# A change to a kernel

A Trainium2 kernel in Tile. Each change is traced through the code before it is run; then its result is given, and at the end why.

## The inputs

From the reference program:

~~~python
kernel_name = 'mk_cond_resid_d4_seqx_r4_9d0153'
~~~

The reference program's inputs, by name, type and shape:

~~~text
x: float32 [32, 64, 1024]
itok_B_78_3631: int32 [32]
itok_B_0_15: int32 [32]
itok_B_1_14: int32 [32]
itok_B_2_6: int32 [32]
L0_cond_log_dt: float32 [64]
L0_cond_C: float32 [64, 64, 2]
L0_cond_log_A_real: float32 [64, 64]
L0_cond_A_imag: float32 [64, 64]
L0_cond_D: float32 [64]
L1_cond_weight: float32 [16, 1024, 1024]
L2_cond_weight: float32 [16, 1024, 1024]
L3_cond_W_gate: float32 [2752, 1024]
L3_cond_W_up: float32 [2752, 1024]
L3_cond_W_down: float32 [1024, 2752]
L3_cond_A_gate: float32 [1, 16, 16, 1024]
L3_cond_B_gate: float32 [1, 16, 2752, 16]
L3_cond_A_up: float32 [1, 16, 16, 1024]
L3_cond_B_up: float32 [1, 16, 2752, 16]
L3_cond_A_down: float32 [1, 16, 16, 2752]
L3_cond_B_down: float32 [1, 16, 1024, 16]
~~~

## The kernel

This version passes the check below. Parts that the changes do not touch are left out, as marked.

~~~python
import math
from contextlib import ExitStack
import concourse.bass as bass
import concourse.tile as tile
from concourse import mybir
from concourse._compat import with_exitstack
F32 = mybir.dt.float32
I32 = mybir.dt.int32
AF = mybir.ActivationFunctionType
ALU = mybir.AluOpType
PE = mybir.EngineType.PE
SP = mybir.EngineType.SP
POOL = mybir.EngineType.Pool
P = 128
B, H, L = 32, 64, 1024
NS = 64
KT = L // P
NCK = 4
BC = B // NCK
TC = BC * H
F = 2752
FM = F // (2 * P)
FH = FM * P
REST = P // 2
BLOCKS = ((0, FM // 2), (FM // 2, FM))
MB = FM // 2
EARLY = 16
FIRST_LOADS = 8
ROTATING = 9
HA = 4
SEG = 3
TH = TC // 2
KH = KT // 2
R = 16
S = 32
NE = 16
NPIECE = 2 * BC
STEPS = 5
AT_GATED, AT_DOWN = 4, 5
GROUPS = (4, 4, 8, 8, 8, 8, 8, 8, 8)
HG = max(GROUPS)
LQ = 32
KROW = P + L
TWO_PI = 2.0 * math.pi
MAGIC = 1.5 * 2.0**23
# ... lines 46 to 50 left out
PI_IN = 3.1415925
CO_LVAL = 0
CO_SEL = CO_LVAL + 2 * LQ
CO_HALF = CO_SEL + LQ
CO_SGN = CO_HALF + 1
CO_POS = CO_SGN + 1
CO_R = CO_POS + KT
CO_OFF = CO_R + 1
CO_BM = CO_OFF + FM + 1
CO_N = CO_BM + 2 * H
@with_exitstack
def kernel_body(
# ... lines 63 to 79 left out
    bgu: bass.AP,
    bd: bass.AP,
    wr: bass.AP,
    wd_rest: bass.AP,
    out: bass.AP,
):
    nc = tc.nc
    cpool = ctx.enter_context(tc.tile_pool(name="cpool", bufs=1))
    xpool = ctx.enter_context(tc.tile_pool(name="xpool", bufs=2))
    wpool = ctx.enter_context(tc.tile_pool(name="wpool", bufs=ROTATING))
    psum = ctx.enter_context(
        tc.tile_pool(name="psum", bufs=8, space=bass.MemoryType.PSUM)
    )
    dpool = ctx.enter_context(
        tc.tile_pool(name="dpool", bufs=1, space=bass.MemoryType.DRAM)
    )
    def ps_tile(name):
        return psum.tile([P, 512], F32, tag="ps", name=name)
    cst = cpool.tile([P, CO_N], F32, tag="cst", name="cst")
    bmask = cst[:, CO_BM : CO_BM + 2 * H]
    def x_tile(c):
        return xpool.tile([P, KT, TC], F32, tag="x", name=f"x{c}")
    ctx.enter_context(tc.manual_schedule(engines={PE}))
# ... lines 103 to 105 left out
    epool = first.enter_context(tc.tile_pool(name="epool", bufs=1, side="right"))
    early = [epool.tile([P, L], F32, tag=f"e{i}", name=f"early{i}") for i in range(EARLY)]
# ... lines 108 to 111 left out
    cd = dpool.tile([NCK - 1, P, H // HA, HA * KT * BC], F32, tag="cd", name="cd")
    ids_sb = cpool.tile([1, 3 * B], I32, tag="ids", name="ids_sb")
    nc.sync.dma_start(ids_sb, ids)
    loads = []
    def layers(c):
        for b in range(c * BC, (c + 1) * BC + 1):
            if b < (c + 1) * BC:
                yield 0, b
            if b > c * BC:
                yield 1, b - 1
    def adapter_id(layer, b, last):
        with ExitStack() as after:
            if len(last) > 3:
                after.enter_context(tc.issue_after(last[-4]))
            return nc.values_load(
                ids_sb[0:1, layer * B + b : layer * B + b + 1],
                engines=[SP],
                min_val=0,
                max_val=NE - 1,
            )
    def load_weight(e, layer, b, kt, own):
        name = f"wa{layer}_{b}_{kt}"
        wt = early.pop(0) if own else wpool.tile([P, L], F32, tag="w", name=name)
        w = (w1, w2)[layer]
        load = nc.sync.dma_start(wt, w[bass.ds(e, 1), kt].rearrange("e p f -> p (e f)"))
        return wt, load.ins
    own = {3 * i + 2 for i in range(len(early))}
    held = {}
    def first_weights():
        rotating = [k for k in range(3 * len(early)) if k not in own][:ROTATING]
        last, at_ = [], None
        for k in sorted([*own, *rotating]):
            layer, b = list(layers(0))[k // KT]
            if at_ != k // KT:
                at_, e = k // KT, adapter_id(layer, b, last)
                last.append(None)
            held[k], last[-1] = load_weight(e, layer, b, k % KT, k in own)
            yield
# ... lines 150 to 164 left out
    before = first_weights()
    def fetch(ha):
        for _ in range(FIRST_LOADS if ha == 0 else 1):
            next(before, None)
    convolution(tc, cst, consts, xt, xf, ssm, lens, xs[0], cd, ps_tile, fetch)
    for _ in before:
        pass
    came = {}
    last_add = []
    def bring(c, quarters):
        if quarters[0] == 0:
            xs.append(x_tile(c))
            with tc.issue_after(done_first[0]):
                nc.sync.dma_start(xs[c], xt[:, c])
        n = H // HA // 4
        for q in quarters:
            t = wpool.tile([P, n * HA, KT * BC], F32, tag="w", name=f"cv{c}_{q}")
            with tc.issue_after(done_first[0]):
                nc.sync.dma_start(
                    t.rearrange("p i k -> p (i k)"),
                    cd[c - 1, :, q * n : (q + 1) * n].rearrange("p g e -> p (g e)"),
                )
            came[q] = t
    def take(c, quarters):
        n = H // 4
        for q in quarters:
            xv = xs[c].rearrange("p k (b h) -> p (k b) h", h=H)[:, :, q * n : (q + 1) * n]
            with tc.issue_after(last_add[-1]):
                nc.vector.tensor_add(xv, xv, came.pop(q).rearrange("p i k -> p k i"))
    il = cpool.tile([P, 3 * NCK], I32, tag="il", name="il")
    nc.sync.dma_start(il, ids_lora)
    rowf = cpool.tile([P, 3 * NCK], F32, tag="rowf", name="rowf")
# ... lines 197 to 199 left out
    rows_half = cpool.tile([P, NCK, 2], I32, tag="rowh", name="rows_half")
    nc.vector.tensor_copy(rows_half.rearrange("p c t -> p (c t)"), rowf[:, NCK:])
    rows = cpool.tile([P, NCK, FM + 1], I32, tag="rows", name="rows")
# ... lines 203 to 210 left out
    ypool = ctx.enter_context(tc.tile_pool(name="ypool", bufs=2, reuse_waits="tile"))
    def adapter(layer, b):
        c, lo = b // BC, (b % BC) * H
# ... lines 214 to 226 left out
        y = ypool.tile([P, 512], F32, tag="y", name=f"y{layer}_{b}")
# ... lines 228 to 230 left out
    def adapters(c):
        for layer, b in layers(c):
            yield adapter(layer, b)
    for _ in adapters(0):
# ... lines 235 to 237 left out
    hpool = ctx.enter_context(tc.tile_pool(name="hpool", bufs=1, reuse_waits="tile"))
    gpool = ctx.enter_context(tc.tile_pool(name="gpool", bufs=2, reuse_waits="tile"))
    def gather(t, table, at_):
        nc.gpsimd.indirect_dma_start(
            out=t,
            out_offset=None,
            in_=table,
            in_offset=bass.IndirectOffsetOnAxis(ap=at_, axis=0),
        )
    def b_rows(c, piece):
        t = gpool.tile([P, 4, P], F32, tag="bgu", name=f"bgu_{c}_{piece}")
        gather(t.rearrange("p g f -> p (g f)"), bgu, rows[:, c, piece : piece + 1])
        return t
    apool = ctx.enter_context(
        tc.tile_pool(name="apool", bufs=MB, side="right", reuse_waits="tile")
    )
    cols = []
    def columns(table, c, n, name):
        raw = gpool.tile([P, BC, n, R], F32, tag="raw", name=f"raw_{name}", bufs=1)
        for b in range(BC):
            with ExitStack() as after:
                if len(cols) > 3:
                    after.enter_context(tc.issue_after(cols[-4]))
                e = nc.values_load(
                    ids_sb[0:1, 2 * B + c * BC + b : 2 * B + c * BC + b + 1],
                    engines=[POOL],
                    min_val=0,
                    max_val=NE - 1,
                )
            load = nc.gpsimd.dma_start(
                raw[:, b], table[bass.ds(e, 1)].rearrange("e p n r -> (e p) n r")
            )
            cols.append(load.ins)
        t = gpool.tile([P, n, BC, R], F32, tag="at", name=f"at_{name}", bufs=1)
        nc.scalar.copy(t, raw.rearrange("p b n r -> p n b r"))
        return t.rearrange("p n b r -> p n (b r)")
    FIRST, SECOND = slice(0, P // 2), slice(P // 2, P)
    tms = {}
    for name in "gu":
        tms[name] = hpool.tile([P, 2 * H], F32, tag=f"tm_{name}", name=f"tm_{name}")
    rest1 = hpool.tile([P, TC], F32, tag="rest1", name="rest1")
    rest2 = hpool.tile([P, 2, TH], F32, tag="rest2", name="rest2")
    def pair(j):
        return slice(2 * R * j, 2 * R * (j + 1))
    def low_rank(at, n, x_of, name):
        ps = ps_tile(f"pl_{name}")[:, : 2 * H]
        for i in range(n):
            x_i = x_of(i)
            for j in range(BC // 2):
                nc.tensor.matmul(
                    ps[pair(j)],
                    at[:, i, pair(j)],
                    x_i[:, 2 * H * j : 2 * H * (j + 1)],
                    start=(i == 0),
                    stop=(i == n - 1),
                )
        return ps
    def low_rank_down(at, acts, name, last):
        v = gpool.tile([P, 2 * H], F32, tag="tv", name=f"tv_{name}", bufs=2)
        ps = low_rank(at, len(acts), lambda i: acts[i], name)
        nc.vector.tensor_mul(v, ps, bmask)
        if last is not None:
            nc.vector.tensor_add(v, v, last)
            for j in range(BC // 2):
                t = rest2[pair(j % 2), j // 2, 2 * H * (j % 2) :][:, : 2 * H]
                nc.vector.tensor_copy(t, v[pair(j)])
        return v
    def expand(bt, name, groups):
        banks = [ps_tile(f"pe{j}_{name}") for j in range(BC // 2)]
        n = max(at_ for _, at_ in groups) + 1
        for g, (table, at_) in enumerate(groups):
            for j, ps in enumerate(banks):
                nc.tensor.matmul(
                    ps[:, at_ * 2 * H : (at_ + 1) * 2 * H],
                    bt[pair(j), g],
                    tms[table][pair(j)],
                    start=(g == 0),
                    stop=True,
                    skip_group_check=True,
                )
        lt = gpool.tile([P, 4, TC], F32, tag="lt", name=f"lt_{name}", bufs=1)
        for j, ps in enumerate(banks):
            nc.scalar.copy(
                lt[:, :n, 2 * H * j : 2 * H * (j + 1)],
                ps[:, : n * 2 * H].rearrange("p (i t) -> p i t", i=n),
            )
        return lt
    def stationary(w, n, name):
        s = gpool.tile([P, 3, KH, P], F32, tag="s", name=f"s_{name}")
        a11, a12, a21, a22 = (w[i][:, k, :n, :] for i in (0, 1) for k in (0, 1))
        s1, s2, s4 = (s[:, i, :n, :] for i in range(3))
        nc.vector.tensor_add(s1, a21, a22)
        nc.vector.tensor_sub(s2, s1, a11)
        nc.vector.tensor_sub(a21, a11, a21)
        nc.vector.tensor_sub(s4, a12, s2)
        return a11, a12, s4, a22, s1, s2, a21
    def moving(b11, b12, b21, b22, t1, t2, t3, t4):
        nc.vector.tensor_sub(t1, b12, b11)
        nc.vector.tensor_sub(t2, b22, t1)
        nc.vector.tensor_sub(t3, b22, b12)
        nc.vector.tensor_sub(t4, b21, t2)
        return b11, b21, b22, t4, t1, t2, t3
    def gated(c, m, xb, between):
        lt = expand(b_rows(c, m), f"{c}_{m}", (("g", 0), ("g", 1), ("u", 2), ("u", 3)))
        lt = lt.rearrange("p (g i) t -> p g i t", g=2)
        cs = []
        for g, w in enumerate((wg, wu)):
            name = f"{c}_{m}_{g}"
            wt = []
            for i in (0, 1):
                t = wpool.tile([P, 2, KH, P], F32, tag="w", name=f"wf{i}_{name}")
                nc.sync.dma_start(t.rearrange("p k s f -> p (k s f)"), w[i, m])
                wt.append(t)
            ws = stationary(wt, KH, name)
            def product(ps, j, start):
                for kt in range(KH):
                    nc.tensor.matmul(
                        ps,
                        ws[j][:, kt, :],
                        xb[j][:, kt, :],
                        start=start and kt == 0,
                        stop=kt == KH - 1,
                        skip_group_check=True,
                    )
            pa, pb, pc = (ps_tile(f"pf{i}_{name}")[:, :TH] for i in range(3))
            cq = gpool.tile([P, 4, TH], F32, tag=f"c{g}", name=f"c_{name}", bufs=1)
            u = gpool.tile([P, TH], F32, tag="u", name=f"u_{name}")
            product(pa, 0, True)
            nc.scalar.copy(u, pa)
            product(pb, 5, True)
            nc.scalar.copy(cq[:, 3], pb)
            nc.vector.tensor_add(u, cq[:, 3], u)
            product(pc, 6, True)
            nc.vector.tensor_add(cq[:, 3], pc, u)
            product(pb, 4, True)
            nc.vector.tensor_add(cq[:, 3], pb, cq[:, 3])
            product(pa, 1, False)
            nc.scalar.copy(cq[:, 0], pa)
            product(pb, 2, False)
            nc.vector.tensor_add(cq[:, 1], pb, u)
            product(pc, 3, False)
            nc.vector.tensor_add(cq[:, 2], pc, u)
            cf = cq.rearrange("p q t -> p (q t)")
            done = nc.vector.tensor_add(cf, cf, lt[:, g].rearrange("p i t -> p (i t)"))
            last_add.append(done.ins)
            cs.append(cq)
            between(2 * m + g)
        act = apool.tile([P, 2, TC], F32, tag="act", name=f"act_{c}_{m}")
        a = act.rearrange("p i (t n) -> p (i t) n", t=2)
        nc.scalar.activation(a, cs[0], AF.Sigmoid)
        nc.vector.tensor_mul(a, a, cs[0])
        nc.vector.tensor_mul(a, a, cs[1])
        return act
    def rest(c):
        bt = b_rows(c, FM)
        for i in range(3):
            wt = wpool.tile([P, KT, P], F32, tag="w", name=f"wr{i}_{c}")
            nc.sync.dma_start(wt.rearrange("p k f -> p (k f)"), wr[i])
            if i == 2:
                lt = expand(bt, f"{c}_rest", (("g", 0), ("u", 1), ("u", 2), ("g", 2)))
                nc.vector.tensor_add(cs[0], pss[0], lt[:, 0])
                nc.vector.tensor_add(cs[1], pss[1], lt[:, 1])
                nc.scalar.activation(rest1, cs[0], AF.Sigmoid)
                nc.vector.tensor_mul(rest1, rest1, cs[0])
                nc.vector.tensor_mul(rest1, rest1, cs[1])
            elif i == 0:
                pss = []
                cr = gpool.tile([P, 3, KH, P], F32, tag="s", name=f"cr_{c}")
                cs = [cr[:, j].rearrange("p k f -> p (k f)") for j in range(3)]
            ps = ps_tile(f"pr{i}_{c}")
            for kt in range(KT):
                nc.tensor.matmul(
                    ps,
                    wt[:, kt, :],
                    xs[c][:, kt, :],
                    start=(kt == 0),
                    stop=(kt == KT - 1),
                )
            pss.append(ps)
        v, up = cs[2], cs[0]
        nc.vector.tensor_add(v, pss[2], lt[:, 2])
        nc.scalar.copy(up[SECOND], v[FIRST])
        a = rest2.rearrange("p i t -> p (i t)")
        nc.gpsimd.memset(a[FIRST], 0.0)
        nc.scalar.activation(a[SECOND], v[SECOND], AF.Sigmoid)
        nc.vector.tensor_mul(a[SECOND], a[SECOND], v[SECOND])
        nc.vector.tensor_mul(a[SECOND], a[SECOND], up[SECOND])
    def prepare(c, name):
        x_c = xs[c]
        at = columns(ag if name == "g" else au, c, KT, f"{name}_{c}")
        ps = low_rank(at, KT, lambda i: x_c[:, i, :], f"{name}_{c}")
        nc.vector.tensor_mul(tms[name], ps, bmask)
        if name == "g":
            return None
        xq = [
            x_c[:, k * KH : (k + 1) * KH, t * TH : (t + 1) * TH]
            for k in (0, 1)
            for t in (0, 1)
        ]
        xd = hpool.tile([P, 7, KH, TH], F32, tag="xd", name=f"xd_{c}")
        for i, q in enumerate((0, 2, 3)):
            nc.scalar.copy(xd[:, 4 + i], xq[q])
        xb = moving(*xq, *(xd[:, i] for i in range(4)))
        return (xd[:, 4], xd[:, 5], xd[:, 6], *xb[3:])
    def ffn(c, xb, others):
# ... lines 443 to 445 left out
        def other(share, of=(2 * FM - STEPS) * AT_GATED + (2 * KH - 3) * AT_DOWN):
            due[0] += share * NPIECE
            while due[1] * of < due[0]:
                next(others, None)
                due[1] += 1
        def between(i):
            if i < STEPS:
                if c + 1 < NCK:
                    if i in (2, 4):
                        take(c + 1, (i - 2, i - 1))
                    if i in (0, 2):
                        bring(c + 1, (i, i + 1))
            else:
                other(AT_GATED)
        rest(c)
        tv = None
        for block, (m0, m1) in enumerate(BLOCKS):
            last = m1 == FM
            n = 2 * MB + (0 if last else 2)
            at = columns(ad[:, block, :, :n], c, n, f"d{block}_{c}")
            acts = []
            for m in range(m0, m1):
                acts.append(gated(c, m, xb, between))
            ins = [act[:, i, :] for i in (0, 1) for act in acts]
            if last:
                wl = gpool.tile([P, 2, 2, L // 2], F32, tag="wl", name=f"wl_{c}", bufs=1)
# ... lines 472 to 477 left out
            else:
                ins += [rest1, rest2.rearrange("p i t -> p (i t)")]
            ab = []
            for i, act in enumerate(acts):
                t3 = apool.tile([P, 4, TH], F32, tag="actd", name=f"actd_{c}_{m0 + i}")
                q = [act[:, h, t * TH : (t + 1) * TH] for h in (0, 1) for t in (0, 1)]
                ab.append(moving(*q, *(t3[:, j] for j in range(4))))
            for h in range(KH):
# ... lines 486 to 493 left out
                for s0 in range(m0, m1, SEG):
                    nt = min(SEG, m1 - s0)
                    end = s0 + nt == m1
                    more = int(end and not last)
                    at_ = s0 + block
                    wt = []
                    for i in (0, 1):
                        t = wpool.tile([P, 2, KH, P], F32, tag="w", name=f"wd{i}_{name}_{s0}")
# ... lines 502 to 510 left out
                    elif end:
                        w = [[wl[:, t, i, h * P : (h + 1) * P] for i in (0, 1)] for t in (0, 1)]
                        tails = {1: (w[0][0], 0), 3: (w[0][1], 0), 4: (w[1][1], 1), 2: (w[1][0], 1)}
                    ws = stationary(wt, nt, f"{name}_{s0}")
                    for j in (0, 5, 6, 4, 1, 3, 2):
                        if end and j in tails:
                            w, t = tails[j]
                            a = rest2[:, t] if last else rest1[:, t * TH : (t + 1) * TH]
                            nc.tensor.matmul(
                                pss[j], w, a, start=False, stop=False, skip_group_check=True
                            )
                        for i in range(nt):
                            m = s0 + i
                            nc.tensor.matmul(
                                pss[j],
                                ws[j][:, i, :],
                                ab[m - m0][j],
                                start=(m == m0 and home[j] % 2 == 0),
                                stop=(m == m1 - 1),
                                skip_group_check=True,
                            )
                    if h == 0 and s0 == m0:
                        tv = low_rank_down(at, ins, f"d{block}_{c}", tv if last else None)
                u = gpool.tile([P, 3, TH], F32, tag="uo", name=f"uo_{name}", bufs=1)
# ... lines 535 to 555 left out
                if not last or h < KH - 3:
# ... lines 557 to 559 left out
    xb = prepare(0, "u")
    for c in range(NCK):
        xb = ffn(c, xb, adapters(c + 1) if c + 1 < NCK else iter(()))
def convolution(tc, cst, consts, xt, xf, ssm, lens, x0, cd, ps_tile, fetch):
    nc = tc.nc
    with ExitStack() as ctx:
        s1 = ctx.enter_context(tc.tile_pool(name="s1", bufs=1))
        s2 = ctx.enter_context(tc.tile_pool(name="s2", bufs=2))
        s3 = ctx.enter_context(tc.tile_pool(name="s3", bufs=3))
        dram = ctx.enter_context(
            tc.tile_pool(name="kdram", bufs=1, space=bass.MemoryType.DRAM)
        )
        par = s1.tile([P, 6, H], F32, tag="par", name="par")
        nc.sync.dma_start(par, ssm)
        nc.sync.dma_start(cst, consts)
        ln = s1.tile([P, B], I32, tag="len", name="ln")
# ... lines 576 to 579 left out
        def small():
            n_small[0] += 1
            return s1.tile([P, H], F32, tag=f"sm{n_small[0]}", name=f"sm{n_small[0]}")
        def col(i):
            return cst[:, i : i + 1]
        def tt(o, a, b, op):
            nc.vector.tensor_tensor(o, a, b, op)
            return o
        def reduced(theta, k):
            nc.vector.tensor_scalar(k, theta, 1.0 / TWO_PI, MAGIC, ALU.mult, ALU.add)
            nc.vector.tensor_scalar(k, k, MAGIC, None, ALU.subtract)
            for part in (C1, C2, C3):
                nc.vector.scalar_tensor_tensor(theta, k, -part, theta, ALU.mult, ALU.add)
            nc.vector.tensor_scalar(theta, theta, PI_IN, -PI_IN, ALU.min, ALU.max)
            return theta
        def cosine(o, r, k):
            nc.scalar.activation(k, r, AF.Abs)
            nc.scalar.activation(o, k, AF.Sin, scale=-1.0, bias=col(CO_HALF))
        def exponential(v):
            n = v.shape[1]
            def new(name, dtype=F32):
                return s1.tile([P, n], dtype, tag=f"ex{name}", name=f"ex{name}")
# ... lines 602 to 618 left out
        def big(g, tag, pool, pairs):
            n = GROUPS[g]
            t = pool.tile([P, (1 + pairs) * HG * LQ], F32, tag=f"b{tag}", name=f"b{tag}{g}")
            if pairs:
                return t[:, : 2 * n * LQ].rearrange("p (i h l) -> p i h l", i=2, h=n)
            return t[:, : n * LQ].rearrange("p (h l) -> p h l", h=n)
        def over_l(g, ap):
            h0, n = sum(GROUPS[:g]), GROUPS[g]
            return ap[:, h0 : h0 + n].unsqueeze(2).to_broadcast([P, n, LQ])
        def powers(g, v, pool, tag):
            o = big(g, tag, pool, True)
            for i in range(2):
                at_ = cst[:, CO_LVAL + i * LQ : CO_LVAL + (i + 1) * LQ]
                at_ = at_.unsqueeze(1).to_broadcast([P, GROUPS[g], LQ])
                nc.gpsimd.tensor_tensor(o[:, i], over_l(g, v), at_, ALU.mult)
            return o
        sized, made = [], []
        def sizes(g):
            rho = powers(g, x, s2, "rho")
            done = nc.scalar.activation(rho, rho, AF.Exp)
            sized.append(done.ins)
            return rho
# ... lines 641 to 689 left out
        kps = dram.tile([H, KROW], F32, tag="kp", name="kp")
        zero = s1.tile([H, P], F32, tag="zero", name="zero")
        nc.gpsimd.memset(zero, 0.0)
        nc.gpsimd.dma_start(kps[:, :P], zero)
        def kernels(g):
# ... lines 695 to 728 left out
            ks = s2.tile([LQ, HG, LQ], F32, tag="ks", name=f"ks{g}")
# ... lines 730 to 735 left out
        def convolve(kp, row, ha, between):
            uf = s3.tile([P, HA, KT, B], F32, tag="uf", name=f"uf{ha}", bufs=2)
            nc.sync.dma_start(uf, xf[:, ha : ha + HA])
            fetch(ha)
            tmp = s2.tile([P, HA, KT * B], F32, tag="tmp", name=f"tmp{ha}")
            for i in range(0, HA, 2):
                hk = s3.tile([P, 2, L], F32, tag="hk", name=f"hk{ha + i}")
# ... lines 743 to 773 left out
            co = s1.tile([P, NCK - 1, HA * KT, BC], F32, tag="co", name=f"co{ha}")
# ... lines 775 to 781 left out
        lnf = s1.tile([P, B], F32, tag="lnf", name="lnf")
        mask = s1.tile([P, KT, B], F32, tag="mask", name="mask")
# ... lines 784 to 792 left out
        for g, n in enumerate(GROUPS):
            h0 = sum(GROUPS[:g])
            def more():
                if len(ready) < min(g + 3, len(GROUPS)):
                    ready.append(kernels(len(ready)))
# ... lines 798 to 813 left out
def _layouts(np, v):
# ... lines 815 to 818 left out
    def states(a):
        return np.concatenate([a.T, a.T])
# ... lines 821 to 830 left out
        axis=1,
    )
    def adapters(w):
        w = w.reshape(NE, KT, 4, S, KT, P)
        return w.transpose(0, 4, 5, 2, 1, 3).reshape(NE, KT, P, L)
    def halves(w, axis):
        w = np.moveaxis(w, axis, 0)
        return w[: 2 * FH].reshape(2, FM, P, -1), w[2 * FH :]
    def hidden(w):
        w, left = halves(w, 0)
        w = w.reshape(2, FM, P, KT, P).transpose(0, 1, 4, 3, 2).reshape(2, FM, P, L)
        left = left.reshape(-1, KT, P).transpose(2, 1, 0)
        return w, left[:, :, :P], left[:, :, P:]
    wg, wg1, wg2 = hidden(v["L3_cond_W_gate"])
    wu, wu1, wu2 = hidden(v["L3_cond_W_up"])
    wr = np.stack([wg1, wu1, np.concatenate([wu2, wg2], axis=2)])
    wd, left = halves(v["L3_cond_W_down"], 1)
    wd = wd.reshape(2, FM, P, 2, KH, P).transpose(3, 4, 2, 0, 1, 5)
    left1 = np.zeros((2, KH, P, 2, 1, P), np.float32)
    left1[:, :, :, 0, 0] = left[:P].reshape(P, 2, KH, P).transpose(1, 2, 0, 3)
    wd = np.concatenate([wd[..., :MB, :], left1, wd[..., MB:, :]], axis=4)
    def a_columns(a):
        return a[0].reshape(NE, R, KT, P).transpose(0, 3, 2, 1)
    ag, au = a_columns(v["L3_cond_A_gate"]), a_columns(v["L3_cond_A_up"])
    a, left = halves(v["L3_cond_A_down"][0].reshape(NE * R, F), 1)
    a = a.reshape(2, 2, MB, P, NE, R).transpose(4, 1, 3, 0, 2, 5)
    ad = np.zeros((NE, 2, P, 2 * MB + 2, R), np.float32)
    ad[:, :, :, : 2 * MB] = a.reshape(NE, 2, P, 2 * MB, R)
    left = left.reshape(P + REST, NE, R).transpose(1, 0, 2)
    ad[:, 0, :, 2 * MB] = left[:, :P]
    ad[:, 0, REST:, 2 * MB + 1] = left[:, P:]
    def b_rows(b):
        b, left = halves(b[0].transpose(1, 0, 2).reshape(F, NE * R), 0)
        return b.transpose(1, 3, 0, 2), left.T
    (bg, bg_left), (bu, bu_left) = b_rows(v["L3_cond_B_gate"]), b_rows(v["L3_cond_B_up"])
    bgu = np.zeros((FM + 1, NE * R, 4, P), np.float32)
    bgu[:FM] = np.concatenate([bg, bu], axis=2)
# ... lines 868 to 875 left out
    arrays = {
# ... lines 877 to 893 left out
        "wr": wr.reshape(3, P, L),
# ... lines 895 to 897 left out
def kernel(**inputs):
# ... lines 899 to 903 left out
    args = [
        nc.dram_tensor(
# ... lines 906 to 909 left out
    out = nc.dram_tensor("out_y", (NCK, KT, P, TC), F32, kind="ExternalOutput").ap()
# ... lines 911 to 919 left out
~~~

## The check

Each version is built for the chip and then run in the instruction-level simulator with its race detector on. The run must end, and the outputs must be finite and agree with the reference within bounds. A version can fail by a data race, a semaphore race, a deadlock, NaN or inf, wrong values, a read of memory that it has not written, or a refusal by the build. The simulator fills memory that was never written with NaN and refuses most reads of bytes that still belong to an earlier tile. Tile gives a tile its slot at its first write; tiles of one tag take their slots in the order in which the code first writes them, while other ready work may be reordered; a deadlock over slots is found when the kernel is built.

## Change 1, to the kernel above

~~~diff
--- before.py
+++ after.py
@@ -22,21 +22,24 @@
 FM = F // (2 * P)
 FH = FM * P
 REST = P // 2
-BLOCKS = ((0, FM // 2), (FM // 2, FM))
-MB = FM // 2
+BLOCKS = ((0, 2), (2, 6), (6, FM))
+MB = 4
+MG = 2
+NG = FM // MG
 EARLY = 16
 FIRST_LOADS = 8
 ROTATING = 9
 HA = 4
-SEG = 3
+SEG = (2, 4, 2)
 TH = TC // 2
 KH = KT // 2
+TQ, KQ = TH // 2, KH // 2
+QP = KQ * P
 R = 16
 S = 32
 NE = 16
 NPIECE = 2 * BC
-STEPS = 5
-AT_GATED, AT_DOWN = 4, 5
+AT_GATED, AT_DOWN = 3, 5
 GROUPS = (4, 4, 8, 8, 8, 8, 8, 8, 8)
 HG = max(GROUPS)
 LQ = 32
@@ -79,6 +82,7 @@
     ad: bass.AP,
     bgu: bass.AP,
     bd: bass.AP,
+    wq: bass.AP,
     wr: bass.AP,
     wd_rest: bass.AP,
     out: bass.AP,
@@ -249,11 +253,18 @@
         gather(t.rearrange("p g f -> p (g f)"), bgu, rows[:, c, piece : piece + 1])
         return t
     apool = ctx.enter_context(
-        tc.tile_pool(name="apool", bufs=MB, side="right", reuse_waits="tile")
+        tc.tile_pool(name="apool", bufs=MB // MG, side="right", reuse_waits="tile")
     )
+    phase = ExitStack()
+    ctx.enter_context(phase)
+    qpool = [phase.enter_context(
+        tc.tile_pool(name="qpool", bufs=1, side="right", reuse_waits="tile")
+    )]
+    sums = [dpool.tile([7, P, 4 * QP], F32, tag=f"sums{i}", name=f"sums{i}") for i in range(2 * NG)]
+    parts = [dpool.tile([4, P, 3 * QP], F32, tag=f"parts{i}", name=f"parts{i}") for i in range(2 * NG)]
     cols = []
-    def columns(table, c, n, name):
-        raw = gpool.tile([P, BC, n, R], F32, tag="raw", name=f"raw_{name}", bufs=1)
+    def columns(table, c, n, name, tag):
+        raw = gpool.tile([P, BC, n, R], F32, tag=tag, name=f"raw_{name}", bufs=1)
         for b in range(BC):
             with ExitStack() as after:
                 if len(cols) > 3:
@@ -292,12 +303,13 @@
                     stop=(i == n - 1),
                 )
         return ps
-    def low_rank_down(at, acts, name, last):
+    def low_rank_down(at, acts, name, tv, last):
         v = gpool.tile([P, 2 * H], F32, tag="tv", name=f"tv_{name}", bufs=2)
         ps = low_rank(at, len(acts), lambda i: acts[i], name)
         nc.vector.tensor_mul(v, ps, bmask)
-        if last is not None:
-            nc.vector.tensor_add(v, v, last)
+        if tv is not None:
+            nc.vector.tensor_add(v, v, tv)
+        if last:
             for j in range(BC // 2):
                 t = rest2[pair(j % 2), j // 2, 2 * H * (j % 2) :][:, : 2 * H]
                 nc.vector.tensor_copy(t, v[pair(j)])
@@ -322,33 +334,73 @@
                 ps[:, : n * 2 * H].rearrange("p (i t) -> p i t", i=n),
             )
         return lt
-    def stationary(w, n, name):
-        s = gpool.tile([P, 3, KH, P], F32, tag="s", name=f"s_{name}")
+    def sides(a11, a12, a21, a22, s1, s2, s3, s4):
+        nc.vector.tensor_add(s1, a21, a22)
+        nc.vector.tensor_sub(s2, s1, a11)
+        nc.vector.tensor_sub(s3, a11, a21)
+        nc.vector.tensor_sub(s4, a12, s2)
+        return a11, a12, s4, a22, s1, s2, s3
+    def stationary(w, n, s):
         a11, a12, a21, a22 = (w[i][:, k, :n, :] for i in (0, 1) for k in (0, 1))
         s1, s2, s4 = (s[:, i, :n, :] for i in range(3))
-        nc.vector.tensor_add(s1, a21, a22)
-        nc.vector.tensor_sub(s2, s1, a11)
-        nc.vector.tensor_sub(a21, a11, a21)
-        nc.vector.tensor_sub(s4, a12, s2)
-        return a11, a12, s4, a22, s1, s2, a21
+        return sides(a11, a12, a21, a22, s1, s2, a21, s4)
+    def s_tile(pool, name):
+        return pool.tile([P, 3, KH, P], F32, tag="s", name=f"s_{name}")
     def moving(b11, b12, b21, b22, t1, t2, t3, t4):
         nc.vector.tensor_sub(t1, b12, b11)
         nc.vector.tensor_sub(t2, b22, t1)
         nc.vector.tensor_sub(t3, b22, b12)
         nc.vector.tensor_sub(t4, b21, t2)
         return b11, b21, b22, t4, t1, t2, t3
-    def gated(c, m, xb, between):
-        lt = expand(b_rows(c, m), f"{c}_{m}", (("g", 0), ("g", 1), ("u", 2), ("u", 3)))
-        lt = lt.rearrange("p (g i) t -> p g i t", g=2)
-        cs = []
-        for g, w in enumerate((wg, wu)):
-            name = f"{c}_{m}_{g}"
+    def low_rank_of(c, gi, g):
+        name = f"{c}_{gi}_{g}"
+        lt = expand(b_rows(c, 2 * gi + g), name, [("gu"[g], i) for i in range(4)])
+        return lt.rearrange("p (i m) t -> p i m t", i=2)
+    def halves(c, gi, g, o, xb, between):
+        name = f"{c}_{gi}_{g}"
+        w = (wg, wu)[g]
+        lt = low_rank_of(c, gi, g)
+        wts, sts, sides_of = [], [], []
+        for m in range(MG):
             wt = []
             for i in (0, 1):
-                t = wpool.tile([P, 2, KH, P], F32, tag="w", name=f"wf{i}_{name}")
-                nc.sync.dma_start(t.rearrange("p k s f -> p (k s f)"), w[i, m])
+                t = wpool.tile([P, 2, KH, P], F32, tag="w", name=f"wf{i}_{name}_{m}")
+                nc.sync.dma_start(t.rearrange("p k s f -> p (k s f)"), w[i, MG * gi + m])
                 wt.append(t)
-            ws = stationary(wt, KH, name)
+            st = s_tile((gpool, qpool[0])[m], f"{name}_{m}")
+            wts.append(wt)
+            sts.append(st)
+            sides_of.append(stationary(wt, KH, st))
+        def kept(q):
+            src = [
+                [wts[m][0] for m in range(MG)],
+                [wts[m][1] for m in range(MG)],
+                [sts[m][:, 0:2] for m in range(MG)],
+                [sts[m][:, 2:3] for m in range(MG)],
+            ][q]
+            n = 1 if q == 3 else 2
+            t = qpool[0].tile([P, 2, 4, KQ, P], F32, tag="kept", name=f"kept{q}_{name}", bufs=2)
+            a11, a12, a21, a22 = (
+                src[m][:, :, k * KQ : (k + 1) * KQ, :] for m in range(MG) for k in range(2)
+            )
+            sides(a11, a12, a21, a22, *(t[:, :n, i] for i in range(4)))
+            nc.gpsimd.dma_start(
+                sums[2 * gi + g][2 * q : 2 * q + n].rearrange("j p e -> p j e"),
+                t[:, :n].rearrange("p j i k f -> p j (i k f)"),
+            )
+        def kept_parts():
+            d = parts[2 * gi + g]
+            for lo, n, at_ in ((0, 1, [wts[m][1][:, 0:1] for m in range(MG)]), (1, 3, sts)):
+                to = d[lo : lo + n].rearrange("j p e -> p j e")
+                nc.gpsimd.dma_start(
+                    to[:, :, : 2 * QP], at_[0][:, :n].rearrange("p j k f -> p j (k f)")
+                )
+                nc.gpsimd.dma_start(
+                    to[:, :, 2 * QP :],
+                    at_[1][:, :n, KQ:].rearrange("p j k f -> p j (k f)"),
+                )
+        for m in range(MG):
+            ws = sides_of[m]
             def product(ps, j, start):
                 for kt in range(KH):
                     nc.tensor.matmul(
@@ -359,37 +411,131 @@
                         stop=kt == KH - 1,
                         skip_group_check=True,
                     )
-            pa, pb, pc = (ps_tile(f"pf{i}_{name}")[:, :TH] for i in range(3))
-            cq = gpool.tile([P, 4, TH], F32, tag=f"c{g}", name=f"c_{name}", bufs=1)
-            u = gpool.tile([P, TH], F32, tag="u", name=f"u_{name}")
+            pa, pb, pc = (ps_tile(f"pf{i}_{name}_{m}")[:, :TH] for i in range(3))
+            c11, c12, c21, c22 = (
+                o[:, i, m, t * TH : (t + 1) * TH] for i in (0, 1) for t in (0, 1)
+            )
+            u = gpool.tile([P, TH], F32, tag="u", name=f"u_{name}_{m}")
             product(pa, 0, True)
             nc.scalar.copy(u, pa)
             product(pb, 5, True)
-            nc.scalar.copy(cq[:, 3], pb)
-            nc.vector.tensor_add(u, cq[:, 3], u)
+            nc.scalar.copy(c22, pb)
+            nc.vector.tensor_add(u, c22, u)
             product(pc, 6, True)
-            nc.vector.tensor_add(cq[:, 3], pc, u)
+            nc.vector.tensor_add(c22, pc, u)
             product(pb, 4, True)
-            nc.vector.tensor_add(cq[:, 3], pb, cq[:, 3])
+            nc.vector.tensor_add(c22, pb, c22)
+            if m == 0:
+                kept_parts()
+            kept(2 * m)
             product(pa, 1, False)
-            nc.scalar.copy(cq[:, 0], pa)
+            nc.scalar.copy(c11, pa)
             product(pb, 2, False)
-            nc.vector.tensor_add(cq[:, 1], pb, u)
+            nc.vector.tensor_add(c12, pb, u)
             product(pc, 3, False)
-            nc.vector.tensor_add(cq[:, 2], pc, u)
-            cf = cq.rearrange("p q t -> p (q t)")
-            done = nc.vector.tensor_add(cf, cf, lt[:, g].rearrange("p i t -> p (i t)"))
-            last_add.append(done.ins)
-            cs.append(cq)
-            between(2 * m + g)
-        act = apool.tile([P, 2, TC], F32, tag="act", name=f"act_{c}_{m}")
-        a = act.rearrange("p i (t n) -> p (i t) n", t=2)
-        nc.scalar.activation(a, cs[0], AF.Sigmoid)
-        nc.vector.tensor_mul(a, a, cs[0])
-        nc.vector.tensor_mul(a, a, cs[1])
+            nc.vector.tensor_add(c21, pc, u)
+            kept(2 * m + 1)
+            o_m = o[:, :, m]
+            done = nc.vector.tensor_add(o_m, o_m, lt[:, :, m])
+            between()
+        last_add.append(done.ins)
+    def quarters(c, gi, g, o, xb, between):
+        name = f"{c}_{gi}_{g}"
+        lt = low_rank_of(c, gi, g)
+        at_sums = {0: 0, 1: 1, 6: 2, 3: 3, 4: 4, 5: 5, 2: 6}
+        at_parts = {6: 0, 4: 1, 5: 2, 2: 3}
+        raw = {0: 0, 1: 1, 3: 2}
+        def load(j):
+            tb = wpool.tile([P, 3, KQ, P], F32, tag="w", name=f"wb{j}_{name}")
+            src = wq[2 * gi + g, raw[j]] if j in raw else parts[2 * gi + g][at_parts[j]]
+            nc.sync.dma_start(tb.rearrange("p i k f -> p (i k f)"), src)
+            ta = wpool.tile([P, 4, KQ, P], F32, tag="w", name=f"wa{j}_{name}")
+            nc.sync.dma_start(
+                ta.rearrange("p i k f -> p (i k f)"), sums[2 * gi + g][at_sums[j]]
+            )
+            a11, a12, a22 = (tb[:, i] for i in range(3))
+            s1, s2, s3, s4 = (ta[:, i] for i in range(4))
+            return a11, a12, s4, a22, s1, s2, s3
+        def unit(js):
+            n = len(js)
+            ws = [load(j) for j in js]
+            def product(ps, i, start):
+                for w, j, to in zip(ws, js, range(n)):
+                    for k in range(KQ):
+                        nc.tensor.matmul(
+                            ps[:, to * TQ : (to + 1) * TQ],
+                            w[i][:, k, :],
+                            xb[:, j, SLOT[i], k, :],
+                            start=start and k == 0 and to == 0,
+                            stop=k == KQ - 1,
+                            skip_group_check=True,
+                        )
+            js_ = "".join(map(str, js))
+            banks = [ps_tile(f"pq{i}_{name}_{js_}")[:, : n * TQ] for i in range(5 - n)]
+            pa, pb, pc, pd = (banks + banks[1:2])[:4]
+            t = gpool.tile([P, 4, 2 * TQ], F32, tag="t", name=f"t_{name}_{js_}", bufs=1)
+            c11, c12, c21, c22 = (t[:, i, : n * TQ] for i in range(4))
+            u = gpool.tile([P, 2 * TQ], F32, tag="u", name=f"u_{name}_{js_}")[:, : n * TQ]
+            product(pa, 0, True)
+            nc.scalar.copy(u, pa)
+            product(pb, 5, True)
+            nc.scalar.copy(c22, pb)
+            nc.vector.tensor_add(u, c22, u)
+            product(pc, 6, True)
+            nc.vector.tensor_add(c22, pc, u)
+            product(pd, 4, True)
+            nc.vector.tensor_add(c22, pd, c22)
+            product(pa, 1, False)
+            nc.scalar.copy(c11, pa)
+            for i in (3, 2) if n == 1 else (2, 3):
+                ps, to = ((pd, c12), (pc, c21))[i - 2]
+                product(ps, i, False)
+                nc.vector.tensor_add(to, ps, u)
+            return [
+                t[:, :, i * TQ : (i + 1) * TQ].rearrange("p (m q) n -> p m q n", m=2)
+                for i in range(n)
+            ]
+        def quarter(t):
+            return [
+                t[:, i, :, q * TH : (q + 1) * TH].rearrange("p m (q n) -> p m q n", q=2)
+                for i in (0, 1)
+                for q in (0, 1)
+            ]
+        add = nc.vector.tensor_add
+        c11, c12, c21, c22 = quarter(o)
+        l11, l12, _, _ = quarter(lt)
+        p1, p6 = unit((0, 5))
+        add(c12, p1, p6)
+        add(c11, p1, l11)
+        p2, p7 = unit((1, 6))
+        add(c21, c12, p7)
+        add(c11, c11, p2)
+        between()
+        p5, p3 = unit((4, 2))
+        add(c22, c21, p5)
+        add(c12, c12, p5)
+        add(c12, c12, p3)
+        (p4,) = unit((3,))
+        add(c12, c12, l12)
+        add(c21, c21, p4)
+        done = add(o[:, 1], o[:, 1], lt[:, 1])
+        last_add.append(done.ins)
+        between()
+    def gated(c, gi, xb, between):
+        f = quarters if c else halves
+        act = apool.tile([P, 2, MG, TC], F32, tag="act", name=f"act_{c}_{gi}")
+        f(c, gi, 0, act, xb, lambda: between(2 * gi))
+        sg = gpool.tile([P, 2, MG, TC], F32, tag="cu", name=f"sg_{c}_{gi}", bufs=1)
+        for i in (0, 1):
+            nc.scalar.activation(sg[:, i], act[:, i], AF.Sigmoid)
+            nc.vector.tensor_mul(act[:, i], act[:, i], sg[:, i])
+        up = gpool.tile([P, 2, MG, TC], F32, tag="cu", name=f"up_{c}_{gi}", bufs=1)
+        f(c, gi, 1, up, xb, lambda: between(2 * gi + 1))
+        for i in (0, 1):
+            nc.vector.tensor_mul(act[:, i], act[:, i], up[:, i])
         return act
     def rest(c):
-        bt = b_rows(c, FM)
+        bt = b_rows(c, 2 * NG)
         for i in range(3):
             wt = wpool.tile([P, KT, P], F32, tag="w", name=f"wr{i}_{c}")
             nc.sync.dma_start(wt.rearrange("p k f -> p (k f)"), wr[i])
@@ -402,7 +548,7 @@
                 nc.vector.tensor_mul(rest1, rest1, cs[1])
             elif i == 0:
                 pss = []
-                cr = gpool.tile([P, 3, KH, P], F32, tag="s", name=f"cr_{c}")
+                cr = s_tile(gpool, f"cr_{c}")
                 cs = [cr[:, j].rearrange("p k f -> p (k f)") for j in range(3)]
             ps = ps_tile(f"pr{i}_{c}")
             for kt in range(KT):
@@ -422,9 +568,10 @@
         nc.scalar.activation(a[SECOND], v[SECOND], AF.Sigmoid)
         nc.vector.tensor_mul(a[SECOND], a[SECOND], v[SECOND])
         nc.vector.tensor_mul(a[SECOND], a[SECOND], up[SECOND])
+    SLOT = (0, 2, 3, 6, 4, 5, 1)
     def prepare(c, name):
         x_c = xs[c]
-        at = columns(ag if name == "g" else au, c, KT, f"{name}_{c}")
+        at = columns(ag if name == "g" else au, c, KT, f"{name}_{c}", "cu")
         ps = low_rank(at, KT, lambda i: x_c[:, i, :], f"{name}_{c}")
         nc.vector.tensor_mul(tms[name], ps, bmask)
         if name == "g":
@@ -434,54 +581,78 @@
             for k in (0, 1)
             for t in (0, 1)
         ]
-        xd = hpool.tile([P, 7, KH, TH], F32, tag="xd", name=f"xd_{c}")
-        for i, q in enumerate((0, 2, 3)):
-            nc.scalar.copy(xd[:, 4 + i], xq[q])
-        xb = moving(*xq, *(xd[:, i] for i in range(4)))
-        return (xd[:, 4], xd[:, 5], xd[:, 6], *xb[3:])
+        if c == 0:
+            xd = qpool[0].tile([P, 7, KH, TH], F32, tag="xd", name=f"xd_{c}")
+            for i, q in enumerate((0, 2, 3)):
+                nc.scalar.copy(xd[:, 4 + i], xq[q])
+            xb = moving(*xq, *(xd[:, i] for i in range(4)))
+            return (xd[:, 4], xd[:, 5], xd[:, 6], *xb[3:])
+        xd = qpool[0].tile([P, 7, 7, KQ, TQ], F32, tag="xd", name=f"xd_{c}")
+        def q_of(k, t):
+            q = xq[2 * k + t].rearrange("p (k s) (t n) -> p k t s n", k=2, t=2)
+            return [q[:, i] for i in (0, 1)]
+        def at_(j):
+            return [xd[:, j, 2 * i : 2 * i + 2] for i in (0, 1)]
+        for i in (0, 1):
+            b11, b12, b21, b22 = (q_of(k, t)[i] for k in (0, 1) for t in (0, 1))
+            moving(b11, b12, b21, b22, *(at_(j)[i] for j in (4, 5, 6, 3)))
+            for j, q in zip(range(3), (b11, b21, b22)):
+                nc.scalar.copy(at_(j)[i], q)
+        b11, b12, b21, b22, t1, t2, t4 = (xd[:, :, i] for i in range(7))
+        moving(b11, b12, b21, b22, t1, t2, b12, t4)
+        return xd
     def ffn(c, xb, others):
         x_c = xs[c]
         ready = None
         due = [0, 0]
-        def other(share, of=(2 * FM - STEPS) * AT_GATED + (2 * KH - 3) * AT_DOWN):
+        def other(share, of=4 * (NG - 1) * AT_GATED + (KH + 1) * AT_DOWN):
             due[0] += share * NPIECE
             while due[1] * of < due[0]:
                 next(others, None)
                 due[1] += 1
+        came_at = [0]
         def between(i):
-            if i < STEPS:
-                if c + 1 < NCK:
-                    if i in (2, 4):
-                        take(c + 1, (i - 2, i - 1))
-                    if i in (0, 2):
-                        bring(c + 1, (i, i + 1))
-            else:
+            if i >= 2:
                 other(AT_GATED)
+            elif c + 1 < NCK:
+                came_at[0] += 1
+                if came_at[0] == 1:
+                    bring(c + 1, (0, 1))
+                if came_at[0] == 3:
+                    take(c + 1, (0, 1))
+                    bring(c + 1, (2, 3))
         rest(c)
         tv = None
         for block, (m0, m1) in enumerate(BLOCKS):
             last = m1 == FM
-            n = 2 * MB + (0 if last else 2)
-            at = columns(ad[:, block, :, :n], c, n, f"d{block}_{c}")
+            n = 2 * (m1 - m0) + (0 if block else 2)
             acts = []
-            for m in range(m0, m1):
-                acts.append(gated(c, m, xb, between))
-            ins = [act[:, i, :] for i in (0, 1) for act in acts]
+            for gi in range(m0 // MG, m1 // MG):
+                acts.append(gated(c, gi, xb, between))
+            at = columns(ad[:, block, :, :n], c, n, f"d{block}_{c}", "t")
+            if c == 0 and last:
+                phase.close()
+                qpool[0] = ctx.enter_context(
+                    tc.tile_pool(name="qpool1", bufs=1, side="right", reuse_waits="tile")
+                )
+            tiles = [act[:, :, m] for act in acts for m in range(MG)]
+            ins = [act[:, i, :] for i in (0, 1) for act in tiles]
             if last:
-                wl = gpool.tile([P, 2, 2, L // 2], F32, tag="wl", name=f"wl_{c}", bufs=1)
+                wl = gpool.tile([P, 2, 2, L // 2], F32, tag="lt", name=f"wl_{c}", bufs=1)
                 for t in (0, 1):
                     wl_t = wl[:, t].rearrange("p i f -> p (i f)")
                     gather(wl_t[FIRST], bd, rows_half[FIRST, c, t : t + 1])
                     with tc.issue_after(done_first[0]):
                         nc.sync.dma_start(wl_t[SECOND], wd_rest)
                 nc.vector.tensor_sub(wl[:, 1, 0], wl[:, 1, 0], wl[:, 1, 1])
-            else:
+            elif block == 0:
                 ins += [rest1, rest2.rearrange("p i t -> p (i t)")]
             ab = []
-            for i, act in enumerate(acts):
-                t3 = apool.tile([P, 4, TH], F32, tag="actd", name=f"actd_{c}_{m0 + i}")
+            for i, act in enumerate(tiles):
+                if i % MG == 0:
+                    t3 = apool.tile([P, MG, 4, TH], F32, tag="actd", name=f"actd_{c}_{m0 + i}")
                 q = [act[:, h, t * TH : (t + 1) * TH] for h in (0, 1) for t in (0, 1)]
-                ab.append(moving(*q, *(t3[:, j] for j in range(4))))
+                ab.append(moving(*q, *(t3[:, i % MG, j] for j in range(4))))
             for h in range(KH):
                 name = f"{c}_{block}_{h}"
                 if last and h >= KH - 2 and c + 1 < NCK:
@@ -491,11 +662,11 @@
                 banks = [ps_tile(f"po{j}_{name}") for j in range(4)]
                 home = {0: 0, 5: 1, 6: 2, 4: 3, 1: 4, 3: 5, 2: 6}
                 pss = [banks[home[j] // 2][:, home[j] % 2 * TH :][:, :TH] for j in range(7)]
-                for s0 in range(m0, m1, SEG):
-                    nt = min(SEG, m1 - s0)
+                for s0 in range(m0, m1, SEG[block]):
+                    nt = min(SEG[block], m1 - s0)
                     end = s0 + nt == m1
-                    more = int(end and not last)
-                    at_ = s0 + block
+                    more = int(end and block == 0)
+                    at_ = s0 + (block > 0)
                     wt = []
                     for i in (0, 1):
                         t = wpool.tile([P, 2, KH, P], F32, tag="w", name=f"wd{i}_{name}_{s0}")
@@ -508,30 +679,27 @@
                         less = wt[0][:, 1, nt]
                         nc.vector.tensor_sub(less, *w)
                         tails = {1: (w[0], 0), 3: (w[1], 0), 4: (w[1], 1), 2: (less, 1)}
-                    elif end:
+                    elif end and last:
                         w = [[wl[:, t, i, h * P : (h + 1) * P] for i in (0, 1)] for t in (0, 1)]
                         tails = {1: (w[0][0], 0), 3: (w[0][1], 0), 4: (w[1][1], 1), 2: (w[1][0], 1)}
-                    ws = stationary(wt, nt, f"{name}_{s0}")
+                    ws = stationary(wt, nt, s_tile(gpool, f"{name}_{s0}"))
                     for j in (0, 5, 6, 4, 1, 3, 2):
-                        if end and j in tails:
+                        terms = [(ws[j][:, i, :], ab[s0 - m0 + i][j]) for i in range(nt)]
+                        if end and (more or last) and j in tails:
                             w, t = tails[j]
                             a = rest2[:, t] if last else rest1[:, t * TH : (t + 1) * TH]
-                            nc.tensor.matmul(
-                                pss[j], w, a, start=False, stop=False, skip_group_check=True
-                            )
-                        for i in range(nt):
-                            m = s0 + i
+                            terms.insert(nt if s0 == m0 else 0, (w, a))
+                        for i, term in enumerate(terms):
                             nc.tensor.matmul(
                                 pss[j],
-                                ws[j][:, i, :],
-                                ab[m - m0][j],
-                                start=(m == m0 and home[j] % 2 == 0),
-                                stop=(m == m1 - 1),
+                                *term,
+                                start=(s0 == m0 and i == 0 and home[j] % 2 == 0),
+                                stop=(end and i == len(terms) - 1),
                                 skip_group_check=True,
                             )
                     if h == 0 and s0 == m0:
-                        tv = low_rank_down(at, ins, f"d{block}_{c}", tv if last else None)
-                u = gpool.tile([P, 3, TH], F32, tag="uo", name=f"uo_{name}", bufs=1)
+                        tv = low_rank_down(at, ins, f"d{block}_{c}", tv, last)
+                u = gpool.tile([P, 3, TH], F32, tag="t", name=f"uo_{name}", bufs=1)
                 p1, p2, p3, p4, p5, p6, p7 = pss
                 x11, x12, x21, x22 = (
                     x_c[:, h + i * KH, t * TH : (t + 1) * TH] for i in (0, 1) for t in (0, 1)
@@ -553,7 +721,9 @@
                     for i in (0, 1):
                         ht = h + i * KH
                         nc.scalar.dma_start(out[c, ht], x_c[:, ht, :])
-                if not last or h < KH - 3:
+                if block == 0 and h == 1 and c + 1 < NCK:
+                    take(c + 1, (2, 3))
+                if block == 1 or (last and h < KH - 3):
                     other(AT_DOWN)
         return ready
     prepare(0, "g")
@@ -844,27 +1014,36 @@
     wg, wg1, wg2 = hidden(v["L3_cond_W_gate"])
     wu, wu1, wu2 = hidden(v["L3_cond_W_up"])
     wr = np.stack([wg1, wu1, np.concatenate([wu2, wg2], axis=2)])
+    def quarters(w):
+        w = w.reshape(2, NG, MG, P, 2, 2, QP)
+        w = np.stack([w[0, :, :, :, 0], w[0, :, :, :, 1], w[1, :, :, :, 1]], axis=1)
+        return np.concatenate([w[:, :, 0, :, 0], w[:, :, 0, :, 1], w[:, :, 1, :, 1]], axis=3)
+    wq = np.stack([quarters(wg), quarters(wu)], axis=1).reshape(2 * NG, 3, P, 3 * QP)
     wd, left = halves(v["L3_cond_W_down"], 1)
     wd = wd.reshape(2, FM, P, 2, KH, P).transpose(3, 4, 2, 0, 1, 5)
     left1 = np.zeros((2, KH, P, 2, 1, P), np.float32)
     left1[:, :, :, 0, 0] = left[:P].reshape(P, 2, KH, P).transpose(1, 2, 0, 3)
-    wd = np.concatenate([wd[..., :MB, :], left1, wd[..., MB:, :]], axis=4)
+    wd = np.concatenate([wd[..., : BLOCKS[0][1], :], left1, wd[..., BLOCKS[0][1] :, :]], axis=4)
     def a_columns(a):
         return a[0].reshape(NE, R, KT, P).transpose(0, 3, 2, 1)
     ag, au = a_columns(v["L3_cond_A_gate"]), a_columns(v["L3_cond_A_up"])
     a, left = halves(v["L3_cond_A_down"][0].reshape(NE * R, F), 1)
-    a = a.reshape(2, 2, MB, P, NE, R).transpose(4, 1, 3, 0, 2, 5)
-    ad = np.zeros((NE, 2, P, 2 * MB + 2, R), np.float32)
-    ad[:, :, :, : 2 * MB] = a.reshape(NE, 2, P, 2 * MB, R)
+    a = a.reshape(2, FM, P, NE, R).transpose(3, 2, 0, 1, 4)
+    ad = np.zeros((NE, len(BLOCKS), P, 2 * MB, R), np.float32)
+    for i, (m0, m1) in enumerate(BLOCKS):
+        n = 2 * (m1 - m0)
+        ad[:, i, :, :n] = a[:, :, :, m0:m1].reshape(NE, P, n, R)
     left = left.reshape(P + REST, NE, R).transpose(1, 0, 2)
-    ad[:, 0, :, 2 * MB] = left[:, :P]
-    ad[:, 0, REST:, 2 * MB + 1] = left[:, P:]
+    n = 2 * BLOCKS[0][1]
+    ad[:, 0, :, n] = left[:, :P]
+    ad[:, 0, REST:, n + 1] = left[:, P:]
     def b_rows(b):
         b, left = halves(b[0].transpose(1, 0, 2).reshape(F, NE * R), 0)
-        return b.transpose(1, 3, 0, 2), left.T
+        b = b.reshape(2, NG, MG, P, NE * R).transpose(1, 4, 0, 2, 3)
+        return b.reshape(NG, NE * R, 2 * MG, P), left.T
     (bg, bg_left), (bu, bu_left) = b_rows(v["L3_cond_B_gate"]), b_rows(v["L3_cond_B_up"])
     bgu = np.zeros((FM + 1, NE * R, 4, P), np.float32)
-    bgu[:FM] = np.concatenate([bg, bu], axis=2)
+    bgu[:FM] = np.stack([bg, bu], axis=1).reshape(FM, NE * R, 4, P)
     bgu[FM, :, 0], bgu[FM, :, 1] = bg_left[:, :P], bu_left[:, :P]
     bgu[FM, :, 2, :REST], bgu[FM, :, 3, REST:] = bu_left[:, P:], bg_left[:, P:]
     bd = v["L3_cond_B_down"][0].transpose(0, 2, 1).reshape(NE * R, L)
@@ -891,6 +1070,7 @@
         "ad": ad,
         "bgu": bgu.reshape((FM + 1) * NE * R, 4 * P),
         "bd": bd,
+        "wq": wq,
         "wr": wr.reshape(3, P, L),
         "wd_rest": v["L3_cond_W_down"][:, F - REST :].T,
     }
~~~

### Trace

1. Hunks in order.
- Constants: three `BLOCKS`, `MB = 4`, `MG = 2`, per-block `SEG`, `TQ`, `KQ`, `QP`; `STEPS` goes.
- `wq` argument.
- `apool` with 2 buffers; new `qpool` inside `phase`; DRAM tiles `sums` and `parts`; `columns` takes a tag.
- `low_rank_down` splits `tv` from `last`.
- `sides`, `stationary`, `s_tile`, `low_rank_of`, `halves` (c = 0), `quarters` (c > 0), `gated` per pair of m.
- `rest` reads piece `2 * NG`; `prepare` builds a two-level `xd`.
- `ffn`: step counts, `columns` after `gated`, pool swap, tags `lt` and `t`, `terms` list, moved `take`.
- Host layouts for `wq`, `wd`, `ad`, `bgu`.

2. Numbers. FM = 10, NG = 5, TC = 512, TH = 256, TQ = 128, KH = 4, KQ = 2, QP = 256. The blocks hold groups 0; 1,2; 3,4.

3. Does SBUF still fit? Bytes per partition:
- `xpool` 32768, `wpool` 36864, `ypool` (y) 4096, `hpool` 1024+2048+2048 = 5120.
- `gpool`: bgu 4096, s 12288, u 2048, lt 8192, t 4096, cu 8192, at 4096, tv 1024 = 44032.
- `apool`: (8192+8192)·2 = 32768.
- `qpool`: kept 16384 + xd 28672 + s 6144 = 51200; `qpool1`: 7·7·2·128·4 = 50176.
- The printed `cpool` tiles are about 1.7 KB.

The sum is about 208576 against about 212,800. The old total by the same count: `hpool` 33792, `gpool` 59392, `apool` 40960, giving about 209600. The new one is 1024 smaller, and the unprinted tiles are common to both. Space holds.

4. Pool swap. `phase.close()` runs at c = 0 in the last block, after `gated` for group 4. The last uses of the c = 0 `xd`, the second `s` and `kept` are all in `halves`, traced before it. `qpool` was on top of the right side above `apool`, so closing it and opening `qpool1` keeps stack order. `prepare(1, "u")` follows at the end of that block, provided the omitted call still sits under `h >= KH - 2`, and reads `qpool[0]`, by then the new pool.

5. What do `sums` and `parts` hold? After `stationary`, `wt[0]` holds operands 0 and 1, `wt[1]` holds 6 (s3 over a21) and 3, and `st` holds 4, 5, 2. `kept(0..3)` writes rows 0-1, 2-3, 4-5, 6 in that order: 0,1,6,3,4,5,2. This equals `at_sums`. `parts` row 0 is operand 6 and rows 1-3 are 4,5,2, equal to `at_parts`. In each, the first 512 columns are m=0 with both K halves (a11, a12), and the last 256 are `at_[1][:, :n, KQ:]` (a22). `load` unpacks a11,a12,a22 and s1..s4 in the same order. Rows 0,1,3 come from `wq`: the host stack takes (i,k) = (0,0),(0,1),(1,1), then (m, inner k) = (0,0),(0,1),(1,1), indexed `2 * gi + g`. All match.

6. Is every DRAM row written before c = 1 reads it? c = 0 visits all 5 groups and both g; `kept` runs for q = 0,1 at m = 0 and q = 2,3 at m = 1. All 7 and 4 rows are covered. They are tiles of `dpool`, so the tracked accesses carry the waits.

7. The moving side. `at_(j)` slots are 2k+t, so slots 0..3 are b11,b12,b21,b22. The outer `moving` puts t1,t2,t3,t4 at 4,5,6,3, and the copies fill 0,1,2 with b11,b21,b22. The inner `moving` writes t1→4, t2→5, t3→1 and t4→6; slot 1 is overwritten only after t1 has read it, and t2 and t4 do not need it. `SLOT = (0, 2, 3, 6, 4, 5, 1)` agrees. `q_of` operands have three free dimensions, which fits tensor-tensor's 3-D patterns.

8. PSUM in `unit`. For n = 2, `banks` has 3 entries and `pd` is `pb`. Product 5 starts it; the copy reads it; product 4 restarts it; the vector add reads it; product 2 adds to product 4. The column half `to == 1` never has start, but the start at `to == 0` cleared the bank's bits, so its k = 0 overwrites, as the Trainium skill's PSUM page states. For n = 1 there are 4 banks, `pc` takes 6+3 and `pd` 4+2. The inner results are p1+p2, p1+p6+p5+p3, p1+p6+p7+p4 and p1+p6+p7+p5.

9. Outer combination: c12 = p1+p6; c21 = c12+p7; c22 = c21+p5; c12 += p5+p3; c21 += p4; c11 = p1+l11+p2. l12 and `lt[:, 1]` are each added once. `t` has one buffer; every p is consumed before the next `unit` writes its tile.

10. Low rank. `bgu` host order is (gi,g), then 2·i+m; `low_rank_of` views `(i m)`. `halves` adds `lt[:, :, m]`. Piece 10 remains the rest. For A-down: n = 6, 8, 8; `ins` counts 4+2, 8, 8; the host fills (i, m) and the leftovers at 4 and 5. Agreement throughout.

11. Down loop. Block 0: s0 = 0, nt = 2, `more` = 1, `at_` = 0, and the tail goes last, so start lands on term 0. Block 1: s0 = 2, nt = 4, `at_` = 3, `more` = 0, no tail. Block 2: s0 = 6 then 8, `at_` = 7 and 9, tail inserted at 0 of the second segment, after `low_rank_down` wrote `rest2` at s0 = 6. The host inserts `left1` at index 2, so m = 2 sits at 3. The branch opening before `less = wt[0][:, 1, nt]` is partly left out; `elif end and last` fits a test on `more`, and no more can be said.

12. Steps. `between` at i ≥ 2 gives 4·2·2 = 16 calls ·3 = 48; down gives 4+1 = 5 calls ·5 = 25; the total 73 equals `of`. Sixteen `next` calls serve 16 pieces, all before h = 2 of the last block. At i < 2 the third call takes quarters 0,1 with `last_add` already filled by g = 0; quarters 2,3 are taken at block 0, h = 1, before any adapter starts.

13. Slots of `w`. Four for a `halves`, two `cv`, then four more: ten against nine, but the earliest are freed by work that comes before in code. While an adapter runs between m = 0 and m = 1 at c = 0, `kept(0)`, `kept(1)` and `kept_parts` are behind it and only m = 1's two tiles are held, leaving seven. Adapter's matmul lines are left out; its eight loads would block only if all were held together, which no printed line shows. In `quarters` nothing is held at `between()`.

14. Other single-buffer tags. `cu`: sg is consumed before `up` is written, and `up` before the next; prepare's raw comes after. `lt`: `wl` follows group 4's add and precedes the next rest. `t`: raw is copied into `at` before `uo`. `at`: read at h = 0, replaced from h = 2. `act` and `actd`: two each, released by the previous block's down, earlier in PE order. No cycle appears.

15. Weighing. No fault was found. The riskiest new access is the c ≥ 1 read of `sums`/`parts`, closed by `at_sums`/`at_parts` matching the writes of `kept` and `kept_parts`. The remaining risk is slot pressure from an adapter inside `halves`, and the unseen branch in `ffn`. The forecast is a pass.

Verdict before the run: it passes the check (chance of passing: 77 in 100).

### Result

The version passed the check. It also gave the right result on a Trainium2 chip.

## Why change 1 passed

A near version read memory that it had not written, or went out of bounds:

~~~text
RuntimeError: Attempt to read data for psum tensor po2_0_0_0_3689 (id: 89) accessed memory that's potentially conflicting with
  - pf0_0_0_1_0_3469 (line 101, id: 81)
~~~

From that version to this one:

~~~diff
--- before.py
+++ after.py
@@ -685,18 +685,15 @@
                     ws = stationary(wt, nt, s_tile(gpool, f"{name}_{s0}"))
                     for j in (0, 5, 6, 4, 1, 3, 2):
+                        terms = [(ws[j][:, i, :], ab[s0 - m0 + i][j]) for i in range(nt)]
                         if end and (more or last) and j in tails:
                             w, t = tails[j]
                             a = rest2[:, t] if last else rest1[:, t * TH : (t + 1) * TH]
-                            nc.tensor.matmul(
-                                pss[j], w, a, start=False, stop=False, skip_group_check=True
-                            )
-                        for i in range(nt):
-                            m = s0 + i
+                            terms.insert(nt if s0 == m0 else 0, (w, a))
+                        for i, term in enumerate(terms):
                             nc.tensor.matmul(
                                 pss[j],
-                                ws[j][:, i, :],
-                                ab[m - m0][j],
-                                start=(m == m0 and home[j] % 2 == 0),
-                                stop=(m == m1 - 1),
+                                *term,
+                                start=(s0 == m0 and i == 0 and home[j] % 2 == 0),
+                                stop=(end and i == len(terms) - 1),
                                 skip_group_check=True,
                             )
~~~

The easiest place to break was the first matmul into each output bank in block 0. `SEG = (2, 4, 2)` and `BLOCKS[0] = (0, 2)` make its only segment both first and last: s0 = m0 = 0 and `end` is true. The tail product then falls in the segment that opens the bank.

The near version issued the tail first with `start=False`. The order of j is 0, 5, 6, 4, 1, 3, 2. j = 1 has home 4, so its tail was the first matmul into `po2_0_0_0`. With no start, it adds to whatever the slot holds. The message names exactly that: a read of `po2_0_0_0` over bytes of `pf0_0_0_1_0`. The term for i = 0 then carried `start=True`, which would overwrite the tail. j = 2, home 6, is alike in `po3`. j = 4 and 3 have odd homes, in banks already started.

`terms.insert(nt if s0 == m0 else 0, (w, a))` puts the tail last there, and `start=(s0 == m0 and i == 0 and home[j] % 2 == 0)` falls on term 0. The earlier kernel was protected by `SEG = 3` on five-wide blocks: its tail came at the second segment.

The deciding rule is the Trainium skill's PSUM page: the first matmul of a group clears the bits, and one without that flag accumulates where they are set. The near version on a chip: not run.

The trace in hindsight. The forecast was right. Step 11 decided it: for block 0 "the tail goes last, so start lands on term 0", and for block 2 the tail is inserted at 0 of the second segment, after the bank has been opened. The final weighing ranked the `sums`/`parts` reads as riskiest and did not list this order among the risks. Steps 4, 11 and 13 leaned on left-out lines: where `prepare` is called, the branch before `less`, and the adapter's matmuls. The pass settles for the build and simulator that space holds, that no slot deadlock arises from an adapter inside `halves`, and that the values agree.

To carry over. When segment or block sizes change so that the first segment of an accumulation can also be its last, run the matmul order for each output that opens a bank. Check that the start flag sits on the first matmul actually issued there, extra tail terms included.
